# A change to a kernel

A Trainium2 kernel in raw Bass. Each change is traced through the code before it is run; then its result is given, and at the end why.

## The inputs

From the reference program:

~~~python
kernel_name = 'mk_gnn_resnorm_d2_gnn_r32_9b8321'
~~~

The reference program's inputs, by name, type and shape:

~~~text
x: float32 [3125, 128]
src: int32 [103125]
dst: int32 [103125]
edge_type_8: int32 [103125]
edge_weight: float32 [103125]
L0_gnn_conv_w: float32 [3, 128, 128]
L0_gnn_conv_b: float32 [3, 128]
L0_gnn_lin_w: float32 [128, 512]
L0_gnn_lin_b: float32 [128]
L1_gnn_bases: float32 [4, 128, 128]
L1_gnn_w_comp: float32 [8, 4]
~~~

## The kernel

This version passes the check below. Parts that the changes do not touch are left out, as marked.

~~~python
import concourse.bass as bass
from concourse import mybir
from contextlib import ExitStack
def build_program(nc, x, src, dst, etype, eweight, conv_w, conv_b, lin_w, lin_b, bases, w_comp, out):
    fp32, bf16 = mybir.dt.float32, mybir.dt.bfloat16
    i32, u32 = mybir.dt.int32, mybir.dt.uint32
    ALU = mybir.AluOpType
    ACT = mybir.ActivationFunctionType
    AX = mybir.AxisListType
    ds = bass.ds
    P = 128
    N, D = x.shape
    E = src.shape[0]
    LAYERS = conv_w.shape[0]
    RELS, NB = w_comp.shape
    BLK = 125
    NBLK = N // BLK
    ROWL = E // BLK
    TILES = -(-E // P)
    TPB = 33
    BT = 3
    TB = TPB // BT
    AHEAD = 4
    GB = [0, 12, 24, TPB]
    DN = 112
    DH = 13
    SN = N - DN * DH
    NCHK = -(-SN // P)
    LNODES = SN - P * (NCHK - 1)
    LTILES = -(-(LNODES * TPB) // P) + 6
    TS = TPB * (NCHK - 1) + LTILES
    NW = 64
    PG = -(-DH * DN // (2 * P))
    PAIRS = P * PG
    DC = TS + TS % 2
    EC = DC + PAIRS
    QD = DN // 8
    STEP = [QD * j // TPB for j in range(TPB + 1)]
    QA = 8
    DJ = 15
    DLEFT = NBLK - (TPB - DJ)
    KC = QA - (-DLEFT * QD // TPB)
    KR = QA - (-23 * QD // TPB)
    NP3 = 3 * NB
    ND = NB * NBLK
    assert NCHK == DH + 1 and DN == 8 * QD and KC < QD <= KR < QA + QD - 1 and PG <= 6
    PADN = 4095
    assert N == NBLK * BLK and E == ROWL * BLK and 0 < LNODES <= P
    BW = 5
    QW = BW * NBLK
    WIN = 256
    WUSE = WIN - BW
    UB = 5
    NBUK = UB * P
    PADDED = N + (NBUK * BW - N) // BW * (BW - 1)
    SSTEP = 165
    NSMP = E // SSTEP // BLK
    GRP = 4
    GN = GRP * BW
    NGRP = -(-(N // BW) // GRP)
    CH = 480
    GPC = CH // GN
    NCH = -(-N // CH)
    LASTG = NGRP - GPC * (NCH - 1)
    CW = [CH] * (NCH - 1) + [N - CH * (NCH - 1)]
    SW = [CH] * (NCH - 1) + [LASTG * GN]
    COFF = [CH * NBLK * c for c in range(NCH)]
    ADJ = COFF[-1] + NBLK * SW[-1]
    UBT = 4
    NUB = -(-NBLK // UBT)
    LAG = 4
    FIRST = 4
    WN = 48
    WBACK = 21
    LO = [P * j // TPB - WBACK for j in range(TPB)]
    AT = WBACK
    ABOVE = P - WBACK
    SPLIT = (P * BT) * 7 // TPB - WBACK
    HB = 7
    SPILL = LO[TPB - 1] + WN - P
    MAGIC = 12582912.0
    EPS = 1e-5
    BIG = 6 * P
    TAILR = TILES - BIG
    LEFT = E - (TILES - 1) * P
    ctx = ExitStack()
    with ctx:
        def sb(name, shape, dt):
            return ctx.enter_context(nc.sbuf_tensor(name, shape, dt))
        def sem(name):
            return ctx.enter_context(nc.semaphore(name))
        ps = ctx.enter_context(nc.psum_tensor("ps", [P, 8, 512], fp32))
# ... lines 93 to 113 left out
        def carve(byte, cols, dt, size):
            return arena[:, byte // 2:(byte + cols * size) // 2].bitcast(dt)
# ... lines 116 to 121 left out
        EW = UB * WIN
# ... lines 123 to 131 left out
        RAW = 7 * P
# ... lines 133 to 144 left out
        SLOTS = 4
# ... lines 146 to 152 left out
        OHC = 2 * P * GRP * 2
# ... lines 154 to 158 left out
        def after(byte, size):
            return -(-(byte + size) // 32) * 32
        A_DL = after(12544, 4 * TS)
        A_LO = after(A_DL, 4 * TS)
        A_CO = after(A_LO, 4 * PAIRS)
        A_TY = after(A_CO, 4 * NB * DC)
        A_W = after(A_TY, 4 * EC)
        A_LB = after(A_W, 4 * EC)
        A_DST = after(A_LB, 4 * D)
# ... lines 168 to 171 left out
        A_NODE = 73856
        A_INS = 78592
        A_HI = after(A_INS, 4 * PAIRS)
        A_CD = 90112
        A_YT = after(A_CD, 4 * NB * PAIRS)
        A_S0 = A_TY
        A_S1 = after(A_S0, 4 * DN * ND)
        A_CODE = max(115840, after(A_S1, 4 * DN * ND), after(A_YT, 4 * NBLK * D))
        A_CP = after(A_CODE, 4 * PAIRS)
        A_GAT = after(A_CP, 2 * NP3 * PAIRS)
        A_BN = after(A_GAT, 4 * TPB * D)
# ... lines 183 to 194 left out
        RAWD = (A_H2, after(A_H2, 4 * PAIRS), A_RAW2, A_RAW3)
# ... lines 196 to 210 left out
        carry = work[:, 0, :].rearrange("p (b n) -> p b n", b=NB)
        aggf = work[:, 1, :].rearrange("p (b n) -> p b n", b=NB)
        aggD = work[:, 2, 0:NB * DN].rearrange("p (b n) -> p b n", b=NB)
        accN = [ps[:, k, 0:NB * P].rearrange("p (b n) -> p b n", b=NB) for k in range(3)]
        bnst = carve(A_BN, UBT * 8, fp32, 4).rearrange("p (t s) -> p t s", t=UBT)
        mv = carve(A_BN + 128, NBLK * 2, fp32, 4).rearrange("p (t s) -> p t s", s=2)
        rstd = carve(A_BN + 352, NBLK, fp32, 4)
# ... lines 218 to 223 left out
        x1r = carve(0, NCHK * D, fp32, 4).rearrange("p (s d) -> p s d", s=NCHK)
# ... lines 225 to 227 left out
        x1rD = dinv_all[:, 0:DH * D].rearrange("p (s d) -> p s d", s=DH)
        MOVC = 2 * NP3 * NBLK * 2
# ... lines 230 to 233 left out
        CPW = NP3 * 2 * QD
        coefW = ps[:, 4, CP0:CP0 + CPW]
        coefQ = coefW.bitcast(bf16).rearrange("p (g m t) -> p g m t", m=NP3, t=2)
        coefF = coefP.rearrange("p g m t -> p (g m t)").bitcast(fp32)
        maskP = uall[:, 2 * NBLK * D + 1024:2 * NBLK * D + 1024 + 4 * QD * NBLK].rearrange("p (g v t) -> p g v t", v=NBLK, t=2)
        OCTET_BANKS = ((6, 7), (2, 6), (7, 2))
        def octet_bank(k, w):
            return (6, 2)[w] if k % QD == QD - 1 else OCTET_BANKS[k % QD % 3][w]
        MS = 4
        MOVN = MS * BT * NB * WN
        mov = hT[:, 0:MOVN].rearrange("p (s i b w) -> p s i b w", s=MS, i=BT, b=NB)
        basesS = hT[:, MOVN:MOVN + NB * D].rearrange("p (b d) -> p b d", b=NB)
# ... lines 246 to 265 left out
        table_d = nc.dram_tensor("table_scratch", [N, D], fp32, kind="Internal").ap()
        dinv_d = nc.dram_tensor("dinv_scratch", [NBUK * BW], fp32, kind="Internal").ap()
        start_d = nc.dram_tensor("start_scratch", [NBUK * BW], fp32, kind="Internal").ap()
        edge_d = [nc.dram_tensor(f"edge_scratch{a}", [P, TILES], dt, kind="Internal").ap()
                  for a, dt in enumerate((fp32, u32, fp32, fp32, fp32))]
        h_d = [nc.dram_tensor(f"h_scratch{l}", [P, N], fp32, kind="Internal").ap() for l in range(LAYERS)]
        y_d = nc.dram_tensor("first_term_scratch", [N, D], fp32, kind="Internal").ap()
        x1_d = nc.dram_tensor("x1_scratch", [N, D], fp32, kind="Internal").ap()
# ... lines 274 to 346 left out
        s_se = sem("octet_copied")
# ... lines 348 to 350 left out
        s_dv = sem("dense_variance")
# ... lines 352 to 360 left out
        s_fold = sem("chunk_folded")
        s_low = sem("lower_places_taken")
        s_af = sem("chunk_sum_ready")
        s_fin = sem("chunk_transformed")
        s_fv = sem("chunk_variance")
# ... lines 366 to 369 left out
        s_vch = sem("dve_chain")
# ... lines 371 to 397 left out
        NJ = 2 + 8 + NCH + 6
        def cover(j):
            need = min(N, (j + 1) * UBT * BLK)
            return -(-need // CH)
        def blocks_of(j):
            return range(UBT * j, min(NBLK, UBT * (j + 1)))
        def three(a):
            bank = 1 if a < 2 else 5
            return ps[:, bank:bank + 3, 2 * P * (a % 2):2 * P * (a % 2) + 2 * P]
        def agg_bank(l, c):
            return c % 3 if l == 0 else c % 5
        block = ctx.enter_context(nc.Block())
        GC = UBT * BLK
        GW = [min(N, GC * (c + 1)) - GC * c for c in range(NUB)]
        PASSES = 1 + LAYERS + NB
# ... lines 413 to 431 left out
        def general_pool(pool):
            pool.wait_ge(s_x1d, 16 * NUB)
            pool.wait_ge(s_cp, 1)
            nc.gpsimd.iota(g_iota[:, :], pattern=[[1, N]], base=0, channel_multiplier=0, allow_small_or_imprecise_dtypes=True).then_inc(e_io, 1)
            nc.gpsimd.memset(g_rows[:, :], 1.0).then_inc(e_io, 1)
            nc.gpsimd.memset(g_zero[:, :], 0.0).then_inc(e_io, 1)
# ... lines 438 to 450 left out
        def general_act(act):
            act.wait_ge(e_mm, TILES + 1)
            for c in range(NUB):
                ins = nc.scalar.activation(dinv_all[:, GC * c:GC * c + GW[c]], ps[:, c, 0:GW[c]], ACT.Sqrt, bias=onesf[:, 0:1])
                ins.then_inc(e_sq, 1)
            for l in range(LAYERS):
                for c in range(NUB):
                    act.wait_ge(e_min, NUB * l + c + 1)
                    nc.scalar.activation(work[:, 1, 0:GW[c]], work[:, 1, 0:GW[c]], ACT.Exp).then_inc(e_exp, 1)
            for r in range(2):
                act.wait_ge(e_var, r + 1)
                nc.scalar.activation(g_std[0:BLK, 0:NBLK], g_mv[0:BLK, :, 1], ACT.Sqrt, bias=epst[0:BLK, 0:1]).then_inc(e_std, 1)
        def general_dve(dve, link):
            V = nc.vector
# ... lines 465 to 474 left out
            def onehots(p):
                with dve.Fori(0, TILES) as t:
                    dve.wait_ge(e_mm, t + ((TILES + 1) * p + 1))
                    if p > 0:
                        V.tensor_copy(g_idx1[:, 0:1], g_src[:, ds(t, 1)]).then_inc(e_idx, 1)
                    if p <= LAYERS:
                        V.tensor_scalar(g_hot[:, :], g_iota[:, :], g_dst[:, ds(t, 1)], None, ALU.is_equal).then_inc(e_hot, 1)
                    else:
                        co = g_coef[:, ds(t, 1), p - 1 - LAYERS]
                        V.tensor_scalar(g_hot[:, :], g_iota[:, :], g_dst[:, ds(t, 1)], co, ALU.is_equal, ALU.mult).then_inc(e_hot, 1)
                dve.wait_ge(e_mm, (TILES + 1) * (p + 1))
            onehots(0)
# ... lines 487 to 511 left out
            def take(n, j, into):
                b0, nb = blocks_of(j)[0], len(blocks_of(j))
                dve.wait_ge(e_lin, NUB * n + j + 1)
                o = into[0:BLK, b0:b0 + nb, :]
                V.tensor_tensor(o, ps[0:BLK, 7, 0:nb * D].rearrange("p (s d) -> p s d", d=D), o, ALU.add).then_inc(e_lc, 1)
            def norm(r, v):
                for s in range(NBLK):
                    link(V.bn_stats(g_bn[0:BLK, 0:6], v[0:BLK, s, :]))
                    ins = V.bn_aggr(g_mv[0:BLK, s, :], g_bn[0:BLK, 0:6])
                    ins.then_inc(e_var, 1) if s == NBLK - 1 else link(ins)
                dve.wait_ge(e_std, r + 1)
                link(V.reciprocal(g_std[0:BLK, 0:NBLK], g_std[0:BLK, 0:NBLK]))
                for s in range(NBLK):
                    ins = V.tensor_scalar(v[0:BLK, s, :], v[0:BLK, s, :], g_mv[0:BLK, s, 0:1], g_std[0:BLK, s:s + 1], ALU.subtract, ALU.mult)
                    ins.then_inc((e_x1, e_y)[r], 1) if s == NBLK - 1 else link(ins)
# ... lines 527 to 542 left out
        def general_pe(pe):
            T = nc.tensor
            pe.wait_ge(e_io, 3)
            pe.wait_ge(e_ld, 16 * 8)
            def tiles(p):
                with pe.Fori(0, TILES) as t:
                    if p > 0:
                        pe.wait_ge(e_ga[p - 1], t * 16 + 16)
                    pe.wait_ge(e_hot, t + (TILES * p + 1))
                    for c in range(NUB):
                        last = T.matmul(ps[:, c, 0:GW[c]], g_rows[:, :], g_hot[:, GC * c:GC * c + GW[c]],
                                        start=False, stop=False, skip_group_check=True)
                    last.then_inc(e_mm, 1)
            def clear():
                for c in range(NUB):
                    last = T.matmul(ps[:, c, 0:GW[c]], g_zero[:, :], g_iota[:, 0:GW[c]],
                                    start=True, stop=False, skip_group_check=True)
                last.then_inc(e_mm, 1)
# ... lines 561 to 599 left out
        def _(sp):
# ... lines 601 to 628 left out
            with nc.allow_non_contiguous_dma(reason="a word per node"):
                for w in range(2):
                    for h in range(4):
                        sp.dma_start(wposf[32 * h:32 * h + 32, w, 0:G1], many[w, h]).then_inc(s_stl, 16)
                    for h in range(3):
                        sp.dma_start(wposf[32 * h:32 * h + 32, w, G1:PG], some[w, h]).then_inc(s_stl, 16)
            sp.wait_ge(s_ev, NJ)
            sp.wait_ge(s_tot, 2)
# ... lines 637 to 654 left out
            for j in range(NUB):
                b0, b1 = blocks_of(j)[0], blocks_of(j)[-1] + 1
                sp.wait_ge(s_x1, j + 1)
                sp.dma_start(x1_d[b0 * BLK:b1 * BLK, :].rearrange("(s p) d -> p s d", p=BLK), xb[0:BLK, b0:b1, :]).then_inc(s_x1d, 16)
            sp.dma_start(basesS[:, :, :], bases.rearrange("b i o -> i b o")).then_inc(s_bas, 16)
            FULL = P * (NCHK - 1)
            out_v = out[0:FULL, :].rearrange("(s p) d -> s p d", p=P)
            sp.wait_ge(s_flag, 1)
            covered = sp.value_load(flag[0:1, 0:1], min_val=0, max_val=1)
            with sp.If(covered == 1):
                sp.wait_ge(s_x1d, 16 * NUB)
                sp.dma_start(x1r[:, 0:NCHK - 1, :], x1_d[0:FULL, :].rearrange("(s p) d -> p s d", p=P)).then_inc(s_x1r, 16)
                sp.dma_start(x1r[0:LNODES, NCHK - 1, :], x1_d[FULL:SN, :]).then_inc(s_x1r, 16)
                sp.dma_start(x1rD[0:DN], x1_d[SN:N, :].rearrange("(s p) d -> p s d", p=DN)).then_inc(s_x1r, 16)
                sp.wait_ge(s_y, 1)
                sp.dma_start(out[0:P, :], ystage[:, 0, :]).then_inc(s_out, 16)
                out_w = out[SN:N, :].rearrange("(s p) d -> s p d", p=DN)
                with sp.Fori(1, NCHK - 1) as c:
                    sp.wait_ge(s_dy, c)
                    sp.dma_start(out_w[ds(c - 1, 1), :, :].rearrange("s p d -> (s p) d"), ystageD[0:DN, 0, :]).then_inc(s_dout, 16)
                    sp.wait_ge(s_y, c + 1)
                    sp.dma_start(out_v[ds(c, 1), :, :].rearrange("s p d -> (s p) d"), ystage[:, 0, :]).then_inc(s_out, 16)
                sp.wait_ge(s_dy, DH)
                sp.dma_start(out[N - DN:N, :], ystageD[0:DN, 0, :]).then_inc(s_dout, 16)
                sp.wait_ge(s_y, NCHK)
                sp.dma_start(out[FULL:SN, :], gat[0:LNODES, 0, :]).then_inc(s_out, 16)
# ... lines 681 to 758 left out
        def _(act):
            n = 0
            def take(dest, rows, cols):
                nonlocal n
                act.wait_ge(s_job, n + 1)
                nc.scalar.copy(dest, ps[0:rows, n % 7, 0:cols]).then_inc(s_ev, 1)
                n += 1
# ... lines 766 to 794 left out
            def write_block(c, i, slot):
                region = adj[:, COFF[c]:COFF[c] + NBLK * SW[c]].rearrange("p (s n) -> p s n", s=NBLK)
                k = GPC * c + 2 * i + slot
                act.wait_ge(s_blk, k + 1)
                at = i * (2 * GN) + slot * GN
                nc.scalar.copy(region[:, :, at:at + GN], ps[:, 3 + k % SLOTS, 0:GN * NBLK].rearrange("p (n s) -> p s n", s=NBLK), saturate=False).then_inc(s_ach, 1)
                counts = ps[:, 3 + k % SLOTS, 0:GN * NBLK]
                nc.scalar.activation(above[k % SLOTS], counts, ACT.Relu, bias=minus7[:, 0:1], accum_out=over[:, k:k + 1]).then_inc(s_adj, 1)
            def parts(l, t):
                if t < NUB:
                    b0, nb = blocks_of(t)[0], len(blocks_of(t))
                    act.wait_ge(s_uf, NUB * l + t + 1)
                    nc.scalar.copy(u[0:BLK, b0:b0 + nb, 0, :], work[0:BLK, t % 3, 0:nb * D].rearrange("p (s d) -> p s d", d=D)).then_inc(s_hi, 1)
                if 0 < t <= NUB:
                    b0, nb = blocks_of(t - 1)[0], len(blocks_of(t - 1))
                    act.wait_ge(s_r1, NUB * l + t)
                    nc.scalar.copy(u[0:BLK, b0:b0 + nb, 1, :], work[0:BLK, (t - 1) % 3, 0:nb * D].rearrange("p (s d) -> p s d", d=D)).then_inc(s_mid, 1)
            def exps(l, c):
                act.wait_ge(s_rd, 2 * NCH * l + 2 * c + 2)
                nc.scalar.activation(work[:, 1, 0:CW[c]], work[:, 1, 0:CW[c]], ACT.Exp).then_inc(s_exp, 1)
# ... lines 815 to 870 left out
            with act.If(covered == 1):
                def evict(c, k, half):
                    act.wait_ge(s_sb, c * QD + (k + 1))
                    at = 8 * (k % QD)
                    for w in range(2):
                        o = sD[half][0:BLK, :, at + w:at + 8:2]
                        nc.scalar.copy(o, ps[0:BLK, octet_bank(k, w), 0:4 * ND].rearrange("p (i m) -> p m i", i=4)).then_inc(s_se, 1)
                def root(c):
                    act.wait_ge(s_fv, c + 1)
                    nc.scalar.activation(fst[:, 8:9], fst[:, 7:8], ACT.Sqrt, bias=epst[:, 0:1]).then_inc(s_fs, 1)
                def root_dense(h):
                    act.wait_ge(s_dv, h + 1)
                    nc.scalar.activation(fstD[0:DN, 8:9], fstD[0:DN, 7:8], ACT.Sqrt, bias=epst[0:DN, 0:1]).then_inc(s_dsq, 1)
                def copy_dense(h):
                    act.wait_ge(s_dp, h + 1)
                    nc.scalar.copy(aggD[:, :, :].rearrange("p b n -> p (b n)"), ps[:, 5, 0:NB * DN]).then_inc(s_da, 1)
                def chunk(c, rank, half, following=True):
                    end = QA + QD if following else QD
                    for k in range(QA, end):
                        evict(c, k, half if k < QD else 1 - half)
                        if k == KC and rank >= 1:
                            copy_dense(c - 1)
                        if k == KR and rank >= 1:
                            root_dense(c - 1)
                        if k == KR + 1 and rank >= 1:
                            root(c - 1)
# ... lines 897 to 907 left out
                root(NCHK - 2)
                act.wait_ge(s_fv, NCHK)
                nc.scalar.activation(fst[0:LNODES, 8:9], fst[0:LNODES, 7:8], ACT.Sqrt, bias=epst[0:LNODES, 0:1]).then_inc(s_fs, 1)
            with act.Else():
                general_act(act)
        @block.vector
        def _(dve):
            chain = [0]
            def link(ins):
                chain[0] = chain[0] + 1
                ins.then_inc(s_vch, 1)
                dve.wait_ge(s_vch, chain[0])
            V = nc.vector
# ... lines 921 to 960 left out
            def degrees():
                dve.wait_ge(s_num, 1)
                link(V.tensor_copy(counts[:, :, :], ps[:, 7, 0:UB * (BW + 1)].rearrange("p (b k) -> p b k", b=UB)))
                link(V.tensor_tensor(deg[:, :, :], counts[:, :, 1:BW + 1], counts[:, :, 0:BW], ALU.subtract))
                link(V.memset(totals[:, 2:4], 0.0))
                V.tensor_reduce(totals[:, 0:1], deg[:, :, :], AX.XY, ALU.add).then_inc(s_tot, 1)
                dve.wait_ge(s_tot, 1)
                link(V.tensor_copy(degc[:, :, :], deg[:, :, :]))
                link(V.memset(flagf[:, :], 0.0))
                V.tensor_scalar(deg[:, :, :], deg[:, :, :], 1.0, None, ALU.max).then_inc(s_deg, 1)
            def starts():
                link(V.memset(wposf[:, :, :], 0.0))
                link(V.tensor_copy(nstart[:, :, 0], pos[:, 2, :]))
                for k in range(1, BW):
                    ins = V.scalar_tensor_tensor(nstart[:, :, k], degc[:, :, k - 1], -1.0, nstart[:, :, k - 1], ALU.add, ALU.add)
                    if k < BW - 1:
                        link(ins)
                    else:
                        ins.then_inc(s_st, 1)
                V.tensor_scalar(totals[0:1, 0:1], totals[0:1, 0:1], float(PADDED), None, ALU.subtract).then_inc(s_tot, 1)
            def roots():
                dve.wait_ge(s_sq, 1)
                V.reciprocal(deg[:, :, :], deg[:, :, :]).then_inc(s_dinv, 1)
            BANK0 = [0, 1, 2, 0, 1, 2, 0]
            def onehots(k, pair, first, groups=2):
                if not first:
                    dve.wait_ge(s_blk, k - (SLOTS - 2))
                for a in range(2):
                    w = (P, QW)[a]
                    codes = sT[a][:, ds(k * 8, 8 * groups)].rearrange("p (j t) -> p j t", t=2)
                    V.tensor_tensor(hot[pair][a][:, 0:GRP * groups, 0:w, :], iota_v[:, None, 0:w, :].broadcast_to([P, GRP * groups, w, 2]),
                                    codes[:, :, None, :].broadcast_to([P, GRP * groups, w, 2]), ALU.is_equal).then_inc(s_hot, 1)
            def scaled(l, t):
                b0, nb = blocks_of(t)[0], len(blocks_of(t))
                dve.wait_ge(s_w, NUB * l + t + 1)
                if t >= 3:
                    dve.wait_ge(s_u, NUB * l + t - 2)
                bank = BANK0[t] if l == 0 else 5 + t % 3
                wk = work[0:BLK, t % 3, 0:nb * D].rearrange("p (s d) -> p s d", d=D)
                V.tensor_tensor(wk, ps[0:BLK, bank, 0:nb * D].rearrange("p (s d) -> p s d", d=D),
                                dinv_col[0:BLK, b0:b0 + nb, None].broadcast_to([BLK, nb, D]), ALU.mult).then_inc(s_uf, 1)
# ... lines 1002 to 1050 left out
            def windows():
                dve.wait_ge(s_wev, 4)
                dve.wait_ge(s_nid, 2)
                link(V.tensor_tensor(dstD[:, :], dstD[:, :], nodeD[:, :], ALU.subtract))
                link(V.tensor_scalar(insD[:, :], dstD[:, :], 0.0, None, ALU.is_equal, ALU.add, accum_out=totals[:, 3:4]))
                link(V.tensor_tensor(wE[:, DC:EC], wE[:, DC:EC], insD[:, :], ALU.mult))
                link(V.tensor_scalar(srcHi[:, :], nloD[:, :], 0.5, 1.0 / BLK, ALU.add, ALU.mult))
                link(V.tensor_scalar(srcHi[:, :], srcHi[:, :], -0.5, MAGIC, ALU.add, ALU.add))
                link(V.tensor_scalar(srcHi[:, :], srcHi[:, :], MAGIC, None, ALU.subtract))
                link(V.scalar_tensor_tensor(nloD[:, :], srcHi[:, :], float(-BLK), nloD[:, :], ALU.mult, ALU.add))
                link(V.tensor_tensor(totals[:, 1:2], totals[:, 1:2], totals[:, 3:4], ALU.add))
# ... lines 1062 to 1100 left out
            L = LAYERS - 1
# ... lines 1102 to 1146 left out
            with dve.If(covered == 1):
                def indices(c, g, count=TPB):
                    a, w = GB[g], min(count, GB[g + 1]) - GB[g]
                    if w > 0:
                        V.tensor_copy(idxg[:, a:a + w], srcI[:, ds(c * TPB + a, w)]).then_inc(s_idx, 1)
                for g in range(3):
                    indices(0, g)
# ... lines 1154 to 1156 left out
                link(V.tensor_copy(ps[:, 4, WN:WN + P], iota_b.bitcast(fp32)))
                def moving(c, q, head, n=BT):
                    if q >= MS:
                        dve.wait_ge(s_mu, c * TB + (q - MS + 1))
                    elif not head and q < TB % MS:
                        dve.wait_ge(s_mu, c * TB - (TB % MS - 1 - q))
                    for i in range(n):
                        ins = V.scalar_tensor_tensor(mov[:, q % MS, i, :, :], iotaN.broadcast_to([P, NB, WN]),
                                                     dl[:, ds(c * TPB + (BT * q + i), 1)],
                                                     coefS[:, :, ds(c * TPB + (BT * q + i), 1)].broadcast_to([P, NB, WN]),
                                                     ALU.is_equal, ALU.mult)
                        if i == n - 1:
                            ins.then_inc(s_m, 1)
                HQ = QD // 2
                def refill(h, part, first):
                    if not first:
                        dve.wait_ge(s_md, 2 * (h * QD + (part - 1) * HQ))
                    w, g = CPW // 2, QD
                    V.tensor_copy(coefW[:, w * part:w * part + w], coefF[:, ds(h * CPW + w * part, w)]).then_inc(s_cf, 1)
                    hi = hiP[:, ds(h * (4 * QD) + 2 * g * part, 2 * g)].rearrange("p (g t) -> p g t", t=2)
                    V.tensor_tensor(maskP[:, g * part:g * part + g], iotaP[:, None, 0:NBLK, :].broadcast_to([P, g, NBLK, 2]),
                                    hi[:, :, None, :].broadcast_to([P, g, NBLK, 2]), ALU.is_equal).then_inc(s_mk, 1)
                def prepare(c, k):
                    h, m = c + k // QD, k % QD
                    if m == HQ and h + 1 < DH:
                        refill(h + 1, 0, False)
                    if m == 0 and h >= 1:
                        refill(h, 1, False)
                def octet(c, k):
                    if k >= QA:
                        dve.wait_ge(s_sb, c * QD + (k - 1))
                    elif k >= 2:
                        dve.wait_ge(s_sb, k - 1)
                    lo = loP[:, ds(c * (4 * QD) + 4 * k, 4)].rearrange("p (g t) -> p g t", t=2)
                    V.tensor_tensor(hotD[:, k % 2], iotaP[:, None, :, :].broadcast_to([P, 2, P, 2]),
                                    lo[:, :, None, :].broadcast_to([P, 2, P, 2]), ALU.is_equal).then_inc(s_md, 1)
                    if k % HQ == 0 or k == QA:
                        dve.wait_ge(s_mk, c * 2 + (k // HQ + 1))
                        dve.wait_ge(s_cf, c * 2 + (k // HQ + 1))
                    g = 2 * (k % QD)
                    V.tensor_tensor(movD[:, k % 2], maskP[:, g:g + 2, None, :, :].broadcast_to([P, 2, NP3, NBLK, 2]),
                                    coefQ[:, g:g + 2, :, None, :].broadcast_to([P, 2, NP3, NBLK, 2]), ALU.mult).then_inc(s_md, 1)
                def lower(c):
                    V.memset(aggf[:, :, ABOVE:P], 0.0)
                    V.tensor_tensor(aggf[:, :, 0:ABOVE], accN[0][:, :, AT:P], carry[:, :, 0:ABOVE], ALU.add).then_inc(s_low, 1)
                    dve.wait_ge(s_low, c + 1)
                def upper(c):
                    dve.wait_ge(s_mu, c * TB + TB)
                    link(V.tensor_tensor(aggf[:, :, SPLIT:P], accN[1][:, :, 0:P - SPLIT], aggf[:, :, SPLIT:P], ALU.add))
                    V.tensor_copy(carry[:, :, 0:SPILL], accN[1][:, :, P - SPLIT:P - SPLIT + SPILL]).then_inc(s_fold, 1)
                    dve.wait_ge(s_fold, c + 1)
                def ahead_of(c, batches):
                    dve.wait_ge(s_mu, c * TB + batches)
                    V.tensor_tensor(aggf[:, :, ABOVE:P], accN[0][:, :, 0:AT], aggf[:, :, ABOVE:P], ALU.add).then_inc(s_af, 1)
                def stats(c, bank=3):
                    dve.wait_ge(s_fin, c + 1)
                    yv = ystage[:, 1, :]
                    link(V.tensor_tensor(yv, ps[:, bank, 0:D], x1r[:, ds(c, 1), :].rearrange("p s d -> p (s d)"), ALU.add))
                    link(V.bn_stats(fst[:, 0:6], yv))
                    V.memset(fst[:, 10:11], 0.0)
                    V.bn_aggr(fst[:, 6:8], fst[:, 0:6]).then_inc(s_fv, 1)
                def stats_dense(h, bank=3):
                    dve.wait_ge(s_df, h + 1)
                    yv = ystageD[0:DN, 1, :]
                    link(V.tensor_tensor(yv, ps[0:DN, bank, 0:D], x1rD[0:DN, ds(h, 1), :].rearrange("p s d -> p (s d)"), ALU.add))
                    link(V.bn_stats(fstD[0:DN, 0:6], yv))
                    V.memset(fstD[0:DN, 10:11], 0.0)
                    V.bn_aggr(fstD[0:DN, 6:8], fstD[0:DN, 0:6]).then_inc(s_dv, 1)
                def norm_dense(h, first):
                    dve.wait_ge(s_dsq, h + 1)
                    link(V.reciprocal(fstD[0:DN, 9:10], fstD[0:DN, 8:9]))
                    if not first:
                        dve.wait_ge(s_dout, h * 16)
                    V.tensor_scalar(ystageD[0:DN, 0, :], ystageD[0:DN, 1, :], fstD[0:DN, 6:7], fstD[0:DN, 9:10], ALU.subtract, ALU.mult).then_inc(s_dy, 1)
                    dve.wait_ge(s_dy, h + 1)
                def norm(c, first, into=None):
                    dve.wait_ge(s_fs, c + 1)
                    link(V.reciprocal(fst[:, 9:10], fst[:, 8:9]))
                    if not first:
                        dve.wait_ge(s_out, c * 16)
                    V.tensor_scalar(ystage[:, 0, :], ystage[:, 1, :], fst[:, 6:7], fst[:, 9:10], ALU.subtract, ALU.mult).then_inc(s_y, 1)
                    dve.wait_ge(s_y, c + 1)
                def stats_last():
                    dve.wait_ge(s_fin, NCHK)
                    yv = ystage[0:LNODES, 1, :]
                    link(V.tensor_tensor(yv, ps[0:LNODES, 7, 0:D], x1r[0:LNODES, NCHK - 1, :], ALU.add))
                    link(V.bn_stats(fst[0:LNODES, 0:6], yv))
                    V.bn_aggr(fst[0:LNODES, 6:8], fst[0:LNODES, 0:6]).then_inc(s_fv, 1)
                def norm_last():
                    dve.wait_ge(s_fs, NCHK)
                    link(V.reciprocal(fst[0:LNODES, 9:10], fst[0:LNODES, 8:9]))
                    V.tensor_scalar(gat[0:LNODES, 0, :], ystage[0:LNODES, 1, :], fst[0:LNODES, 6:7], fst[0:LNODES, 9:10], ALU.subtract, ALU.mult).then_inc(s_y, 1)
                def chunk(c, rank, following=TPB):
                    end = QA + QD if following == TPB else QD
                    for q in range(TB):
                        if q == 0:
                            octet(c, QA)
                        moving(c, q, rank == 0)
                        if q == 0 and rank >= 1:
                            indices(c, 1)
                            upper(c - 1)
                            indices(c, 2)
                        for k in range(QA + 1, end):
                            if STEP.index(k - QA) - 1 in range(BT * q, BT * q + BT):
                                prepare(c, k)
                                octet(c, k)
                        if q == 8 and rank >= 1:
                            ahead_of(c, HB)
                            if rank == 1:
                                dve.wait_ge(s_x1r, 48)
                            stats_dense(c - 1)
                        if q == 7:
                            indices(c + 1, 0, following)
                        if q == 9:
                            if rank >= 1:
                                stats(c - 1)
                            else:
                                dve.wait_ge(s_mu, c * TB + HB)
                            lower(c)
                        if q == 10 and rank >= 1:
                            norm_dense(c - 1, rank == 1)
                            norm(c - 1, rank == 1)
# ... lines 1279 to 1288 left out
                C = NCHK - 1
# ... lines 1290 to 1293 left out
                    moving(C, q, False, min(BT, LTILES - BT * q))
                ahead_of(C, 2)
                stats_dense(DH - 1, 6)
                stats(C - 1)
                norm_dense(DH - 1, False)
                few = aggf[:, :, 0:LNODES]
                link(V.tensor_tensor(few, accN[0][:, :, AT:AT + LNODES], carry[:, :, 0:LNODES], ALU.add))
                dve.wait_ge(s_mu, C * TB + -(-LTILES // BT))
                V.tensor_tensor(few, accN[2][:, :, 0:LNODES], few, ALU.add).then_inc(s_af, 1)
                norm(C - 1, False)
                stats_last()
# ... lines 1305 to 1309 left out
        def _(pe):
            T = nc.tensor
# ... lines 1312 to 1318 left out
            def job(parts):
                nonlocal n
                if n >= 7:
                    pe.wait_ge(s_ev, n - 6)
                for o0, o1, src_ap, rows in parts:
                    last = T.transpose(ps[0:src_ap.shape[1], n % 7, o0:o1], src_ap, ident[0:rows, 0:rows])
                last.then_inc(s_job, 1)
                n += 1
# ... lines 1327 to 1347 left out
            def products(l, j):
                bank = BANK0[j] if l == 0 else 5 + j % 3
                for q, s in enumerate(blocks_of(j)):
                    last = T.matmul(ps[0:BLK, bank, D * q:D * (q + 1)], hT[:, BLK * s:BLK * (s + 1)],
                                    wT[:, l, :], start=True, stop=True)
                last.then_inc(s_w, 1)
            def build(k, slot, first, c=None, q0=0, count=0):
# ... lines 1355 to 1358 left out
                for at in range(2 * GRP):
# ... lines 1360 to 1364 left out
                    while done < count * (at + 1) // (2 * GRP):
                        one_row(0, c, q0 + done // 3, done % 3, first=(q0 == 0))
                        done += 1
            def one_row(l, c, s, k, first=False, end=False):
                region = adj[0:BLK, COFF[c]:COFF[c] + NBLK * SW[c]].rearrange("p (s n) -> p s n", s=NBLK)
                return T.matmul(ps[:, agg_bank(l, c), 0:CW[c]], u[0:BLK, s, k, :], region[:, s, 0:CW[c]],
                                start=(first and s == 0 and k == 0), stop=(end and k == 2))
            def rows(l, c, s, first=False, end=False):
                for k in range(3):
                    last = one_row(l, c, s, k, first, end)
                return last
# ... lines 1376 to 1401 left out
            for c in range(1, NCH):
# ... lines 1403 to 1416 left out
                if c == NCH - 1:
                    build(NGRP - 1, 0, False)
                rows(0, c - 1, NBLK - 1, end=True).then_inc(s_agg, 1)
            pe.wait_ge(s_adj, NGRP)
            pe.wait_ge(s_rd, 2 * (NCH - 1 - 3) + 1)
            for s in range(NBLK - 1):
                rows(0, NCH - 1, s, first=(s == 0))
            rows(0, NCH - 1, NBLK - 1, end=True).then_inc(s_agg, 1)
            def node_windows(turn):
                for a in (2 * turn, 2 * turn + 1):
                    for g in range(PG):
                        last = T.transpose(three(a)[:, g // 2, P * (g % 2):P * (g % 2) + P], rawDf[a][:, g, :], ident[:, :])
                    last.then_inc(s_wjob, 1)
            for l in range(1, LAYERS):
# ... lines 1431 to 1440 left out
                for c in range(NCH):
# ... lines 1442 to 1446 left out
                    if l == LAYERS - 1 and c == 3:
                        pe.wait_ge(s_wev, 4)
                        pe.wait_ge(s_tot, 3)
                        pe.wait_ge(s_dl, 1)
                        T.matmul(ps[0:1, 7, 0:3], onesf[:, 0:1], totals[:, 0:3], start=True, stop=True).then_inc(s_totp, 1)
                    for s in range(NBLK - 1):
                        if c == 0 and s % UBT == 0:
                            pe.wait_ge(s_u, NUB * l + s // UBT + 1)
                        rows(l, c, s, first=(s == 0))
                    if c == 0:
                        pe.wait_ge(s_u, NUB * l + NUB)
                    rows(l, c, NBLK - 1, end=True).then_inc(s_agg, 1)
            pe.wait_ge(s_flag, 1)
            pe.wait_ge(s_rel, LAYERS - 1)
# ... lines 1461 to 1475 left out
            with pe.If(covered == 1):
                pe.wait_ge(s_zero, 4)
                def tile(c, j, count):
                    q = j // BT
                    if j % BT == 0:
                        pe.wait_ge(s_g[q], c * (16 * BT) + 16 * min(BT, count - j))
                        pe.wait_ge(s_m, c * TB + (q + 1))
                    if j < (HB * BT if count == TPB else 2 * BT):
                        bank, a = 0, LO[j] + AT
                    elif count == TPB:
                        bank, a = 1, LO[j] - SPLIT
                    else:
                        bank, a = 2, LO[j]
                    last = T.matmul(accN[bank][:, :, a:a + WN], gat[:, j, :], mov[:, q % MS, j % BT, :, :], start=False, stop=False, skip_group_check=True)
                    if j % BT == BT - 1 or j == count - 1:
                        last.then_inc(s_mu, 1)
                def octet(c, k):
                    pe.wait_ge(s_md, 2 * (c * QD + (k + 1)))
                    if k >= 1:
                        pe.wait_ge(s_se, c * (2 * QD) + 2 * k - 1)
                    for i in range(4):
                        g, t = i // 2, i % 2
                        for part in range(3):
                            for w in range(2):
                                rows_of = slice(NW * w, NW * w + NW)
                                cols = movD[rows_of, k % 2, g, NB * part:NB * part + NB, :, t]
                                last = T.matmul(ps[:, octet_bank(k, w), ND * i:ND * i + ND].rearrange("p (b v) -> p b v", b=NB),
                                                hotD[rows_of, k % 2, g, :, t], cols, start=(part == 0), stop=(part == 2))
                    last.then_inc(s_sb, 1)
                def dense(s, half):
                    last = T.matmul(ps[:, 5, 0:NB * DN].rearrange("p (b n) -> p b n", b=NB), xb[0:BLK, s, :],
                                    sD[half][0:BLK].rearrange("p (b v) n -> p b v n", b=NB)[:, :, s, :], start=(s == 0), stop=(s == NBLK - 1))
                    if s == NBLK - 1:
                        last.then_inc(s_dp, 1)
                def finish(c, bank=3):
                    for b in range(NB):
                        last = T.matmul(ps[:, bank, 0:D], aggf[:, b, :], basesS[:, b, :], start=(b == 0), stop=(b == NB - 1))
                    last.then_inc(s_fin, 1)
                def finish_dense(h, bank=3):
                    pe.wait_ge(s_da, h + 1)
                    for b in range(NB):
                        last = T.matmul(ps[0:DN, bank, 0:D], aggD[:, b, :], basesS[:, b, :], start=(b == 0), stop=(b == NB - 1))
                    last.then_inc(s_df, 1)
                def opened(bank, n=2):
                    T.matmul(ps[:, bank, 0:n], zeros[:, 0:P], zeros[:, 0:n], start=True, stop=False, skip_group_check=True)
                def chunk(c, rank, half, following=True):
                    end = QA + QD if following else QD
                    octet(c, QA)
                    if rank >= 1:
                        pe.wait_ge(s_low, c)
                    opened(0, 2 if rank >= 1 else NB * P)
                    for j in range(TPB):
                        if j == HB * BT:
                            if rank >= 1:
                                pe.wait_ge(s_fold, c)
                            opened(1, 2 if rank >= 1 else NB * P)
                        tile(c, j, TPB)
                        if rank >= 1 and j < DLEFT:
                            dense(TPB - DJ + j, 1 - half)
                        if j == DJ:
                            pe.wait_ge(s_se, c * (2 * QD) + 2 * QD)
                        if j >= DJ:
                            dense(j - DJ, half)
                        if rank >= 1:
                            if j == 18:
                                if rank >= 2:
                                    pe.wait_ge(s_fv, c - 1)
                                finish_dense(c - 1)
                            if j == 24:
                                pe.wait_ge(s_af, c)
                                pe.wait_ge(s_dv, c)
                                finish(c - 1)
                        k = QA + STEP[j + 1]
                        if STEP[j] < STEP[j + 1] < QD and k < end:
                            octet(c, k)
                pe.wait_ge(s_var, NUB)
                for k in range(QA):
                    octet(0, k)
                pe.wait_ge(s_x1, NUB)
# ... lines 1555 to 1560 left out
                C = NCHK - 1
                pe.wait_ge(s_low, C)
                opened(0, NB * P)
                opened(2, NB * P)
                for j in range(LTILES):
# ... lines 1566 to 1568 left out
                    if j == LTILES - 1:
                        finish_dense(DH - 1, 6)
                        pe.wait_ge(s_af, C)
                        pe.wait_ge(s_dv, DH - 1)
                        finish(C - 1)
                pe.wait_ge(s_af, C + 1)
                for b in range(NB):
                    last = T.matmul(ps[0:LNODES, 7, 0:D], aggf[:, b, 0:LNODES], basesS[:, b, :], start=(b == 0), stop=(b == NB - 1))
# ... lines 1577 to 1579 left out
_INS = ['x', 'src', 'dst', 'edge_type_8', 'edge_weight', 'L0_gnn_conv_w', 'L0_gnn_conv_b', 'L0_gnn_lin_w',
        'L0_gnn_lin_b', 'L1_gnn_bases', 'L1_gnn_w_comp']
_OUTS = [((3125, 128), 'float32')]
def kernel(**inputs):
# ... lines 1584 to 1589 left out
    for name in _INS:
        a = _np.ascontiguousarray(inputs[name])
        arrays[f"in_{name}_dram"] = a
        args.append(nc.dram_tensor(f"in_{name}_dram", a.shape, _mybir.dt.from_np(a.dtype), kind="ExternalInput").ap())
    for i, (shape, dtype) in enumerate(_OUTS):
        dt = _mybir.dt.from_np(_np.dtype(dtype))
        args.append(nc.dram_tensor(f"out_{i}_dram", shape, dt, kind="ExternalOutput").ap())
# ... lines 1597 to 1601 left out
~~~

## The check

Each version is built for the chip and then run in the instruction-level simulator with its race detector on. The run must end, and the outputs must be finite and agree with the reference within bounds. A version can fail by a data race, a semaphore race, a deadlock, NaN or inf, wrong values, a read of memory that it has not written, or a refusal by the build. The simulator fills memory that was never written with NaN and refuses most reads of bytes that still belong to an earlier tile.

## Change 1, to the kernel above

~~~diff
--- before.py
+++ after.py
@@ -43,7 +43,7 @@
     KR = QA - (-23 * QD // TPB)
     NP3 = 3 * NB
     ND = NB * NBLK
-    assert NCHK == DH + 1 and DN == 8 * QD and KC < QD <= KR < QA + QD - 1 and PG <= 6
+    assert NCHK == DH + 1 and DN == 8 * QD and KC < QD <= KR < QA + QD - 1 and PG <= 6 and QA % 2 == 0 and QD % 2 == 0
     PADN = 4095
     assert N == NBLK * BLK and E == ROWL * BLK and 0 < LNODES <= P
     BW = 5
@@ -211,7 +211,11 @@
         carry = work[:, 0, :].rearrange("p (b n) -> p b n", b=NB)
         aggf = work[:, 1, :].rearrange("p (b n) -> p b n", b=NB)
         aggD = work[:, 2, 0:NB * DN].rearrange("p (b n) -> p b n", b=NB)
-        accN = [ps[:, k, 0:NB * P].rearrange("p (b n) -> p b n", b=NB) for k in range(3)]
+        HW = (NB * P - D) // NB
+        accN = [ps[:, k, 0:NB * w].rearrange("p (b n) -> p b n", b=NB) for k, w in enumerate((P, HW, P))]
+        assert P - SPLIT + SPILL <= HW
+        def turned(bank):
+            return ps[:, 1, NB * HW:NB * HW + D] if bank is None else ps[:, bank, 0:D]
         bnst = carve(A_BN, UBT * 8, fp32, 4).rearrange("p (t s) -> p t s", t=UBT)
         mv = carve(A_BN + 128, NBLK * 2, fp32, 4).rearrange("p (t s) -> p t s", s=2)
         rstd = carve(A_BN + 352, NBLK, fp32, 4)
@@ -236,9 +240,9 @@
         coefQ = coefW.bitcast(bf16).rearrange("p (g m t) -> p g m t", m=NP3, t=2)
         coefF = coefP.rearrange("p g m t -> p (g m t)").bitcast(fp32)
         maskP = uall[:, 2 * NBLK * D + 1024:2 * NBLK * D + 1024 + 4 * QD * NBLK].rearrange("p (g v t) -> p g v t", v=NBLK, t=2)
-        OCTET_BANKS = ((6, 7), (2, 6), (7, 2))
+        OCTET_BANKS = ((2, 3), (6, 7))
         def octet_bank(k, w):
-            return (6, 2)[w] if k % QD == QD - 1 else OCTET_BANKS[k % QD % 3][w]
+            return OCTET_BANKS[k % 2][w]
         MS = 4
         MOVN = MS * BT * NB * WN
         mov = hT[:, 0:MOVN].rearrange("p (s i b w) -> p s i b w", s=MS, i=BT, b=NB)
@@ -1208,17 +1212,17 @@
                 def ahead_of(c, batches):
                     dve.wait_ge(s_mu, c * TB + batches)
                     V.tensor_tensor(aggf[:, :, ABOVE:P], accN[0][:, :, 0:AT], aggf[:, :, ABOVE:P], ALU.add).then_inc(s_af, 1)
-                def stats(c, bank=3):
+                def stats(c, bank=None):
                     dve.wait_ge(s_fin, c + 1)
                     yv = ystage[:, 1, :]
-                    link(V.tensor_tensor(yv, ps[:, bank, 0:D], x1r[:, ds(c, 1), :].rearrange("p s d -> p (s d)"), ALU.add))
+                    link(V.tensor_tensor(yv, turned(bank), x1r[:, ds(c, 1), :].rearrange("p s d -> p (s d)"), ALU.add))
                     link(V.bn_stats(fst[:, 0:6], yv))
                     V.memset(fst[:, 10:11], 0.0)
                     V.bn_aggr(fst[:, 6:8], fst[:, 0:6]).then_inc(s_fv, 1)
-                def stats_dense(h, bank=3):
+                def stats_dense(h, bank=None):
                     dve.wait_ge(s_df, h + 1)
                     yv = ystageD[0:DN, 1, :]
-                    link(V.tensor_tensor(yv, ps[0:DN, bank, 0:D], x1rD[0:DN, ds(h, 1), :].rearrange("p s d -> p (s d)"), ALU.add))
+                    link(V.tensor_tensor(yv, turned(bank)[0:DN], x1rD[0:DN, ds(h, 1), :].rearrange("p s d -> p (s d)"), ALU.add))
                     link(V.bn_stats(fstD[0:DN, 0:6], yv))
                     V.memset(fstD[0:DN, 10:11], 0.0)
                     V.bn_aggr(fstD[0:DN, 6:8], fstD[0:DN, 0:6]).then_inc(s_dv, 1)
@@ -1251,20 +1255,23 @@
                     for q in range(TB):
                         if q == 0:
                             octet(c, QA)
+                            octet(c, QA + 1)
                         moving(c, q, rank == 0)
                         if q == 0 and rank >= 1:
                             indices(c, 1)
                             upper(c - 1)
                             indices(c, 2)
-                        for k in range(QA + 1, end):
+                        for k in range(QA + 2, end, 2):
                             if STEP.index(k - QA) - 1 in range(BT * q, BT * q + BT):
-                                prepare(c, k)
-                                octet(c, k)
-                        if q == 8 and rank >= 1:
-                            ahead_of(c, HB)
+                                for m in (k, k + 1):
+                                    prepare(c, m)
+                                    octet(c, m)
+                        if q == 6 and rank >= 1:
                             if rank == 1:
                                 dve.wait_ge(s_x1r, 48)
                             stats_dense(c - 1)
+                        if q == 8 and rank >= 1:
+                            ahead_of(c, HB)
                         if q == 7:
                             indices(c + 1, 0, following)
                         if q == 9:
@@ -1294,7 +1301,7 @@
                     moving(C, q, False, min(BT, LTILES - BT * q))
                 ahead_of(C, 2)
                 stats_dense(DH - 1, 6)
-                stats(C - 1)
+                stats(C - 1, 3)
                 norm_dense(DH - 1, False)
                 few = aggf[:, :, 0:LNODES]
                 link(V.tensor_tensor(few, accN[0][:, :, AT:AT + LNODES], carry[:, :, 0:LNODES], ALU.add))
@@ -1491,8 +1498,8 @@
                         last.then_inc(s_mu, 1)
                 def octet(c, k):
                     pe.wait_ge(s_md, 2 * (c * QD + (k + 1)))
-                    if k >= 1:
-                        pe.wait_ge(s_se, c * (2 * QD) + 2 * k - 1)
+                    if k >= 2:
+                        pe.wait_ge(s_se, c * (2 * QD) + 2 * (k - 1))
                     for i in range(4):
                         g, t = i // 2, i % 2
                         for part in range(3):
@@ -1507,27 +1514,30 @@
                                     sD[half][0:BLK].rearrange("p (b v) n -> p b v n", b=NB)[:, :, s, :], start=(s == 0), stop=(s == NBLK - 1))
                     if s == NBLK - 1:
                         last.then_inc(s_dp, 1)
-                def finish(c, bank=3):
+                def finish(c, bank=None):
                     for b in range(NB):
-                        last = T.matmul(ps[:, bank, 0:D], aggf[:, b, :], basesS[:, b, :], start=(b == 0), stop=(b == NB - 1))
+                        last = T.matmul(turned(bank), aggf[:, b, :], basesS[:, b, :],
+                                        start=(bank is not None and b == 0), stop=(b == NB - 1), skip_group_check=True)
                     last.then_inc(s_fin, 1)
-                def finish_dense(h, bank=3):
+                def finish_dense(h, bank=None):
                     pe.wait_ge(s_da, h + 1)
                     for b in range(NB):
-                        last = T.matmul(ps[0:DN, bank, 0:D], aggD[:, b, :], basesS[:, b, :], start=(b == 0), stop=(b == NB - 1))
+                        last = T.matmul(turned(bank)[0:DN], aggD[:, b, :], basesS[:, b, :],
+                                        start=(bank is not None and b == 0), stop=(b == NB - 1), skip_group_check=True)
                     last.then_inc(s_df, 1)
                 def opened(bank, n=2):
                     T.matmul(ps[:, bank, 0:n], zeros[:, 0:P], zeros[:, 0:n], start=True, stop=False, skip_group_check=True)
                 def chunk(c, rank, half, following=True):
                     end = QA + QD if following else QD
                     octet(c, QA)
+                    octet(c, QA + 1)
                     if rank >= 1:
                         pe.wait_ge(s_low, c)
                     opened(0, 2 if rank >= 1 else NB * P)
                     for j in range(TPB):
                         if j == HB * BT:
                             if rank >= 1:
-                                pe.wait_ge(s_fold, c)
+                                pe.wait_ge(s_dv, c)
                             opened(1, 2 if rank >= 1 else NB * P)
                         tile(c, j, TPB)
                         if rank >= 1 and j < DLEFT:
@@ -1537,17 +1547,19 @@
                         if j >= DJ:
                             dense(j - DJ, half)
                         if rank >= 1:
-                            if j == 18:
+                            if j == 12:
+                                pe.wait_ge(s_fold, c)
                                 if rank >= 2:
                                     pe.wait_ge(s_fv, c - 1)
+                                opened(1)
                                 finish_dense(c - 1)
                             if j == 24:
                                 pe.wait_ge(s_af, c)
-                                pe.wait_ge(s_dv, c)
                                 finish(c - 1)
                         k = QA + STEP[j + 1]
-                        if STEP[j] < STEP[j + 1] < QD and k < end:
+                        if STEP[j] < STEP[j + 1] < QD and STEP[j + 1] % 2 == 0 and k < end:
                             octet(c, k)
+                            octet(c, k + 1)
                 pe.wait_ge(s_var, NUB)
                 for k in range(QA):
                     octet(0, k)
@@ -1570,7 +1582,7 @@
                         finish_dense(DH - 1, 6)
                         pe.wait_ge(s_af, C)
                         pe.wait_ge(s_dv, DH - 1)
-                        finish(C - 1)
+                        finish(C - 1, 3)
                 pe.wait_ge(s_af, C + 1)
                 for b in range(NB):
                     last = T.matmul(ps[0:LNODES, 7, 0:D], aggf[:, b, 0:LNODES], basesS[:, b, :], start=(b == 0), stop=(b == NB - 1))
~~~

### Trace

**Step 1. Hunks.**
- Assert: QA and QD even.
- `accN[1]` narrows to `HW` columns per basis. `turned(None)` is bank 1, columns `NB * HW` to `NB * HW + D`. A new assert bounds the width.
- `OCTET_BANKS`: even octets (2,3), odd octets (6,7).
- DVE `stats`/`stats_dense`: the default source moves from bank 3 to bank 1's tail.
- DVE `chunk`: octets in pairs, `stats_dense` at q 6 instead of 8.
- Tail: `stats(C - 1, 3)`.
- PE `octet`: waits on s_se `2 * (k - 1)`.
- PE `finish`/`finish_dense`: bank 1's tail by default, without `start`.
- PE `chunk`: paired octets. j 21 waits s_dv instead of s_fold. j 12 waits s_fold, opens bank 1 and runs `finish_dense`. j 24 drops the s_dv wait.
- Tail: `finish(C - 1, 3)`.

**Step 2. Sizes.** D = 128 and N = 3125 come from the output shape and `x.shape`. With NB = 4 (a bank holds NB * 128 fp32), HW = (512-128)/4 = 96. The accumulator takes 0:384 and the tail 384:512. SPLIT = 2688//33 - 21 = 60. LO[32] = 124 - 21 = 103, so SPILL = 23. The assert reads 68 + 23 = 91 <= 96. Tile 21 starts at 60 - 60 = 0 and tile 32 covers 43:91. All inside; QA = 8 and QD = 14 are even.

**Step 3. Octet banks.** Does octet k overwrite an unread octet? Octet k shares banks with k-2, and parity survives a chunk change because 14 is even. Eviction gives two s_se per octet, so octets 0..k-2 make 28c + 2(k-1), exactly the wait. For k = 9, c = 1 that is 44: 22 octets, through old k = 21. While ACT reads (2,3), PE writes (6,7). The row halves w = 0 and 1 always hit different banks, also from octet k to k+1, as the Trainium skill's PSUM page asks of different row tiles.

Bank 3 is now touched by octet 0, after `pe.wait_ge(s_var, NUB)`. Earlier printed users are `agg_bank` and `three`; parts of their readers are left out, so this is not decided further.

**Step 4. Do both sides agree on the pairs?** STEP reaches 2, 4, 6, 8, 10, 12 at indices 5, 10, 15, 19, 24, 29. PE issues 8,9 at the start, then pairs 10, 12, 14, 16, 18, 20 after j = 4, 9, 14, 18, 23, 28. DVE makes them at q = 1, 3, 4, 6, 7, 9, the batches of those j. With end = 14, both stop after 12,13. `prepare` still runs for m = 14 (second part) and m = 21 (HQ = 7). Octet 9 needs no refill.

**Step 5. Hang?** DVE octet k waits for PE octet k-2: octets 16,17 at q 6 need 14,15 from j 14. ACT evicts through 11, then `copy_dense` needs s_dp from j 6, and PE's j 12 needs s_da. `stats_dense` at q 6 needs s_df from j 12, before PE blocks on s_dv at j 21. `root_dense` after evict 18 has s_dv by then. PE octets 20,21 need evicts 18,19, which precede `root`. `root` needs s_fv from q 9, whose s_fin comes from j 24. That j waits on s_af from q 8, which needs seven batches, done at j 20. The circle never closes, and the last chunk's s_dv 12 is reached in chunk 12.

**Step 6. Written bits in bank 1.** At j 12, s_fold >= c shows that `upper(c - 1)` has read the accumulator. `opened(1)` then clears the bits of all quadrants. `finish_dense` without `start` overwrites at b = 0 and adds for b = 1..3. At j 21 `pe.wait_ge(s_dv, c)` shows the dense tail has been read, and `opened(1)` clears again. At j 24 `finish` finds columns 384:512 clear, since tiles touch only 0:384. Overwrite then accumulate is right, and the later tiles carry no start. Values hold.

In rank 0, `opened(1, NB * P)` also covers the tail with zeros, and the j 12 opening of the next chunk clears those bits. From rank 2 on, s_fv >= c-1 guards the older tail read.

**Step 7. Who shares bank 1 in time?** `stats_dense` reads it between j 12 and j 21. PE there writes banks 0 and 5 and octet banks, and stays off bank 1 until s_dv. That one is ordered.

`stats(c - 1)` is the other reader of the tail. Take c = 1. PE at j 24 runs `finish(0)` into bank 1, 384:512, and s_fin reaches 1. The next PE work is `tile(1, 25, TPB)`. With j >= 21 it takes `bank, a = 1, LO[j] - SPLIT` = 96 - 21 - 60 = 15, and writes bank 1. Tiles 26 to 32 follow in the same bank.

On DVE, q 9 runs `moving(9)`, octets 20,21, then `dve.wait_ge(s_fin, c + 1)`, and the `tensor_tensor` reads `turned(None)`: bank 1, 384:512, all partitions.

**Step 8. Does any wait separate them?** Tiles 25 and 26 belong to batch 8, whose s_m came from `moving(8)`. Tile 27 waits on s_m for batch 9, which `moving(9)` posts before `stats` starts. Batch 10's `moving(10)` comes after `stats` in DVE order and so holds tiles 30 to 32, but not 25 to 29. The octet pair after j 28 waits on s_md (posted before `stats`) and s_se up to evict 19, which precedes `root`. PE first waits for s_fv c in the next chunk. Nothing keeps PE off bank 1 during the DVE read.

Columns are disjoint, so no byte is shared. The Trainium skill's PSUM page says disjoint columns do not help: TensorE writing and VectorE reading one bank and quadrant together raises PSUM_COLLISION, and colliding reads mostly return wrong data. The old code read bank 3 here while tiles wrote bank 1.

**Step 9. Rest.** `finish(C - 1, 3)` and `stats(C - 1, 3)` agree on bank 3, and the dense pair agrees on 6. Octets in 2, 3, 6 and 7 are evicted by the s_se wait at j 15 of chunk 12. `ahead_of` reads bank 0 after seven batches, while PE is in bank 1. `evict` of 14,15 writes `sD[1 - half]` only after j 14, past the last `dense(..., 1 - half)` at j 6.

**Step 10. Weighing.** Counts, shapes and written bits hold, and no cycle appears. The one fault is the bank shared by tiles 25 to 29 and the `stats` read, first met in chunk 1. It is unordered on every schedule, right after the semaphore that releases the reader. The forecast is a PSUM bank conflict, with the remaining doubt being whether the detector judges by bank or by bytes.

Verdict before the run: it fails with a data race (chance of passing: 22 in 100).

### Result

The version failed with a data race.

~~~text
PsumBankConflict: PSUM bank conflict (core 0): DVE READ(ps) and the earlier PE WRITE(ps) both use PSUM bank 1, partitions 0-31, and nothing orders them: the earlier instruction is PE instruction #4125 and engine DVE is only synchronized with PE instructions through #4118.
Prior Instruction I-12256 :  PE Matmult out=[dt.float32@ps_set+539:[[4096, 128], [96, 4], [1, 48]]] in=[dt.float32@hT_set+768:[[3125, 128], [1, 192]], dt.float32@arena_set+37920:[[39250, 128], [1, 128]]] start_tensor_calc=False stop_tensor_calc=False tile_size=(128, 128) tile_position=(0, 0) 
Current Instruction I-5051 : DVE TensorTensor wait:S[chunk_transformed]>=1 out=[dt.float32@arena_set+2176:[[39250, 128], [1, 128]]] in=[dt.float32@ps_set+896:[[4096, 128], [1, 128]], dt.float32@arena_set:[[39250, 128], [1, 128]]] op=AluOpType.add  update:S[dve_chain]++1
~~~

## Trying a fix

Steps 7 and 8 found this. The DVE read at ps+896 is bank 1, column 384, in `stats(0)`; the PE write at ps+539, column 27, is tile 28. Its #4125 lies seven past #4118, the last matmul of `finish(0)`. PE must wait for `s_fv`.

~~~diff
--- before.py
+++ after.py
@@ -1557,4 +1557,5 @@
                                 pe.wait_ge(s_af, c)
                                 finish(c - 1)
+                                pe.wait_ge(s_fv, c)
                         k = QA + STEP[j + 1]
                         if STEP[j] < STEP[j + 1] < QD and STEP[j + 1] % 2 == 0 and k < end:
~~~

`stats(c - 1)` posts the c-th `s_fv` after its linked bank read, so tile 25 can no longer overlap it. The risk is a deadlock: before that post DVE needs seven batches, octets through 19 and `s_fin`, all issued by PE by j 24, and `moving(9)` needs only six batches. ACT needs nothing later for those octets. A fault in the tail, so far unreached, remains possible, but the recount finds none. Chance of passing: 87 in 100.

The patched version passed the check.

The pass confirms that no race or deadlock is left in this run, the tail included; it was not run on a chip. The patch cures the fault, with slightly more order than the bank read needs: `s_fv` comes from `bn_aggr`, and `dense(10, half)`, which writes bank 5, is held too. It gives up the overlap of `stats(c - 1)` with tiles 25 to 29. The `rank >= 2` wait at `j == 12` is redundant now if the chunk before such a chunk always has `rank >= 1`; the calls stand in left-out lines, and no run without that wait is shown.

## Why change 1 failed

The rule that decides is the checker's: a PE write and a DVE read in one PSUM bank and the same 32-partition quadrant must be ordered, whatever the columns. Before the change, bank 3 protected these lines: tiles, `dense` and octets in the covered loop used other banks, and `s_dv` and `s_fv` held back the next result written there. A chip is exposed too: the Trainium skill's PSUM page gives status 1004 for such a collision.

The trace in hindsight. The forecast was right, and steps 7 and 8 decided it. Step 2 took NB = 4; the `[96, 4]` in the message confirms it, and HW = 96. Step 3's list of the earlier printed users of bank 3 is too short: `job` reaches it through `n % 7`, and `write_block` reads it through `3 + k % SLOTS`. Step 3 left the earlier readers of bank 3 open because lines are left out; the patched version keeps the new octet banks and passes, so the check finds no conflict there. The doubt in step 10 is settled: the detector goes by bank, here with disjoint columns. Step 5's claim that nothing hangs is borne out past chunk 1 by the patched version, which has one wait more.

To carry over. When a matmul result moves into spare columns of a PSUM bank that accumulates other work, list the PE writes to that bank, in the quadrants that are read, issued after the matmul that posts the reader's semaphore, and find the wait that holds each one until the read is done.
